# Filler matmuls on the tensor engine in the token-free final iterations of the ViT tower's group pipeline

A Trainium2 kernel in raw Bass, reviewed for correctness before it was run.

## The reference

~~~python
import numpy as np
import jax
import jax.numpy as jnp
def _softmax(x, axis=-1):
    return jax.nn.softmax(x, axis=axis)
def _gelu(x):
    return jax.nn.gelu(x, approximate=True)
def _silu(x):
    return jax.nn.silu(x)
def _sigmoid(x):
    return jax.nn.sigmoid(x)
def _layernorm(x, axis=-1, eps=1e-05):
    m = jnp.mean(x, axis=axis, keepdims=True)
    v = jnp.var(x, axis=axis, keepdims=True)
    return (x - m) / jnp.sqrt(v + eps)
def _scatter_add(tgt, idx, src, axis=0):
    return tgt.at[idx].add(src)
def _segment_sum(src, seg, n):
    return jax.ops.segment_sum(src, seg, n)
kernel_name = 'mk_vit_tower_d1_tok_img512_r4_b47b0b'
def setup_inputs(seed: int=0):
    np.random.seed(seed)
    _w = jnp.asarray
    def _rec_inputs():
        import jax
        import jax.numpy as jnp
        _rk = jax.random.key(seed)
        x = -0.000147625 + 0.999875 * jax.random.normal(jax.random.fold_in(_rk, 1), (128, 3, 224, 224), jnp.float32)
        return x
    x = _rec_inputs()
    def _L0_tok_setup():
        import jax, jax.numpy as jnp
        import numpy as np
        N_PATCHES = 8
        PATCH = 28
        C = 3
        IN_D = C * PATCH * PATCH
        HID = 128
        SEQ = N_PATCHES * N_PATCHES + 1
        def _positional_embedding(seq_len, dim):
            i = np.arange(seq_len)[:, None].astype(np.float32)
            j = np.arange(dim)[None, :].astype(np.float32)
            ang = i / np.power(100000.0, j / dim)
            pe = np.where(j % 2 == 0, np.sin(ang), np.cos(ang))
            return jnp.asarray(pe, dtype=jnp.float32)
        key = jax.random.key(seed)
        k1, k2, k3, k4 = jax.random.split(key, 4)
        B = 64
        X = jax.random.normal(k1, (B, C, 224, 224), dtype=jnp.float32)
        bound = 1.0 / np.sqrt(IN_D)
        W = jax.random.uniform(k2, (HID, IN_D), minval=-bound, maxval=bound, dtype=jnp.float32)
        b = jax.random.uniform(k3, (HID,), minval=-bound, maxval=bound, dtype=jnp.float32)
        class_token = jax.random.uniform(k4, (1, HID), dtype=jnp.float32)
        pos_embed = _positional_embedding(SEQ, HID)
        return {'X': X, 'W': W, 'b': b, 'class_token': class_token, 'pos_embed': pos_embed}
    _L0_tok_all = _L0_tok_setup()
    _L0_tok_in = {k: v for k, v in _L0_tok_all.items() if k in ('W', 'b', 'class_token', 'pos_embed')}
    del _L0_tok_all
    def _L0_attn_setup():
        import jax, jax.numpy as jnp
        import numpy as np
        L, B = (512, 8)
        SIZE, NUM_HEADS, QK, V, MAXPOS = (128, 4, 128, 256, 512)
        LN_EPS = 1e-05
        def _multihead_damped_ema(x, p_raw, a_raw, beta, gamma, omega):
            length = x.shape[0]
            residual = x * omega
            xT = jnp.transpose(x, (1, 2, 0))
            p = jax.nn.sigmoid(p_raw)
            q = 1.0 - p * jax.nn.sigmoid(a_raw)
            vander = jnp.arange(length, dtype=x.dtype)[None, None, :] * jnp.log(q)
            kernel = p * beta * jnp.exp(vander)
            scaling = gamma.shape[1] ** (-0.5)
            k = jnp.einsum('dhl,dh->dl', kernel, gamma * scaling)
            n = 2 * length
            out = jnp.fft.irfft(jnp.fft.rfft(xT, n=n) * jnp.fft.rfft(k, n=n), n=n)[..., :length]
            return jax.nn.relu(jnp.transpose(out, (2, 0, 1)) + residual)
        def _simple_rel_pos_bias(w, length, max_positions):
            rel = jnp.arange(length)[None, :] - jnp.arange(length)[:, None]
            return w[max_positions - 1 + rel]
        key = jax.random.key(seed)
        ks = jax.random.split(key, 16)
        n = lambda k, sh, s=0.02: jax.random.normal(k, sh, dtype=jnp.float32) * s
        return {'x': jax.random.normal(ks[0], (L, B, SIZE), dtype=jnp.float32), 'proj_v_w': n(ks[1], (V, SIZE)), 'proj_v_b': jnp.zeros((V,), jnp.float32), 'proj_mx_w': n(ks[2], (QK + V + 2 * SIZE, SIZE)), 'proj_mx_b': jnp.zeros((QK + V + 2 * SIZE,), jnp.float32), 'proj_h_w': n(ks[3], (SIZE, V)), 'proj_h_b': jnp.zeros((SIZE,), jnp.float32), 'qk_weight': n(ks[4], (2, QK)), 'qk_bias': jnp.zeros((2, QK), jnp.float32), 'damping_factor': n(ks[5], (SIZE, NUM_HEADS, 1), 0.2), 'decay_factor': n(ks[6], (SIZE, NUM_HEADS, 1), 0.2), 'ema_expansion': n(ks[7], (SIZE, NUM_HEADS, 1), 1.0), 'ema_kernel_proj': n(ks[8], (SIZE, NUM_HEADS), 1.0), 'ema_residual_w': n(ks[9], (SIZE,), 1.0), 'rel_pos_bias_w': n(ks[10], (2 * MAXPOS - 1,)), 'ln_w': jnp.ones((SIZE,), jnp.float32), 'ln_b': jnp.zeros((SIZE,), jnp.float32)}
    _L0_attn_all = _L0_attn_setup()
    _L0_attn_in = {k: v for k, v in _L0_attn_all.items() if k in ('proj_v_w', 'proj_v_b', 'proj_mx_w', 'proj_mx_b', 'proj_h_w', 'proj_h_b', 'qk_weight', 'qk_bias', 'damping_factor', 'decay_factor', 'ema_expansion', 'ema_kernel_proj', 'ema_residual_w', 'rel_pos_bias_w', 'ln_w', 'ln_b')}
    del _L0_attn_all
    def _L0_ffn_setup():
        import jax, jax.numpy as jnp
        import numpy as np
        B, T, D = (4, 2048, 128)
        E, F, CAP = (8, 512, 1024)
        key = jax.random.key(seed)
        ks = jax.random.split(key, 6)
        s = 0.02
        return {'x': jax.random.normal(ks[0], (B, T, D), dtype=jnp.float32), 'Wr': jax.random.normal(ks[1], (D, E), dtype=jnp.float32) * s, 'W1': jax.random.normal(ks[2], (E, D, F), dtype=jnp.float32) * s, 'b1': jax.random.normal(ks[3], (E, F), dtype=jnp.float32) * s, 'W2': jax.random.normal(ks[4], (E, F, D), dtype=jnp.float32) * s, 'b2': jax.random.normal(ks[5], (E, D), dtype=jnp.float32) * s}
    _L0_ffn_all = _L0_ffn_setup()
    _L0_ffn_in = {k: v for k, v in _L0_ffn_all.items() if k in ('Wr', 'W1', 'b1', 'W2', 'b2')}
    del _L0_ffn_all
    return {'x': x, 'L0_tok_W': _L0_tok_in['W'], 'L0_tok_b': _L0_tok_in['b'], 'L0_tok_class_token': _L0_tok_in['class_token'], 'L0_tok_pos_embed': _L0_tok_in['pos_embed'], 'L0_attn_proj_v_w': _L0_attn_in['proj_v_w'], 'L0_attn_proj_v_b': _L0_attn_in['proj_v_b'], 'L0_attn_proj_mx_w': _L0_attn_in['proj_mx_w'], 'L0_attn_proj_mx_b': _L0_attn_in['proj_mx_b'], 'L0_attn_proj_h_w': _L0_attn_in['proj_h_w'], 'L0_attn_proj_h_b': _L0_attn_in['proj_h_b'], 'L0_attn_qk_weight': _L0_attn_in['qk_weight'], 'L0_attn_qk_bias': _L0_attn_in['qk_bias'], 'L0_attn_damping_factor': _L0_attn_in['damping_factor'], 'L0_attn_decay_factor': _L0_attn_in['decay_factor'], 'L0_attn_ema_expansion': _L0_attn_in['ema_expansion'], 'L0_attn_ema_kernel_proj': _L0_attn_in['ema_kernel_proj'], 'L0_attn_ema_residual_w': _L0_attn_in['ema_residual_w'], 'L0_attn_rel_pos_bias_w': _L0_attn_in['rel_pos_bias_w'], 'L0_attn_ln_w': _L0_attn_in['ln_w'], 'L0_attn_ln_b': _L0_attn_in['ln_b'], 'L0_ffn_Wr': _L0_ffn_in['Wr'], 'L0_ffn_W1': _L0_ffn_in['W1'], 'L0_ffn_b1': _L0_ffn_in['b1'], 'L0_ffn_W2': _L0_ffn_in['W2'], 'L0_ffn_b2': _L0_ffn_in['b2']}
def reference(x, L0_tok_W, L0_tok_b, L0_tok_class_token, L0_tok_pos_embed, L0_attn_proj_v_w, L0_attn_proj_v_b, L0_attn_proj_mx_w, L0_attn_proj_mx_b, L0_attn_proj_h_w, L0_attn_proj_h_b, L0_attn_qk_weight, L0_attn_qk_bias, L0_attn_damping_factor, L0_attn_decay_factor, L0_attn_ema_expansion, L0_attn_ema_kernel_proj, L0_attn_ema_residual_w, L0_attn_rel_pos_bias_w, L0_attn_ln_w, L0_attn_ln_b, L0_ffn_Wr, L0_ffn_W1, L0_ffn_b1, L0_ffn_W2, L0_ffn_b2):
    import jax
    import jax.numpy as jnp
    def _L0_tok_ref(X, W, b, class_token, pos_embed):
        import jax, jax.numpy as jnp
        import numpy as np
        N_PATCHES = 8
        PATCH = 28
        C = 3
        IN_D = C * PATCH * PATCH
        HID = 128
        SEQ = N_PATCHES * N_PATCHES + 1
        def _positional_embedding(seq_len, dim):
            i = np.arange(seq_len)[:, None].astype(np.float32)
            j = np.arange(dim)[None, :].astype(np.float32)
            ang = i / np.power(100000.0, j / dim)
            pe = np.where(j % 2 == 0, np.sin(ang), np.cos(ang))
            return jnp.asarray(pe, dtype=jnp.float32)
        B = X.shape[0]
        patches = X.reshape(B, C, N_PATCHES, PATCH, N_PATCHES, PATCH)
        patches = patches.transpose(0, 2, 4, 1, 3, 5).reshape(B, N_PATCHES * N_PATCHES, IN_D)
        tokens = jnp.einsum('bpi,hi->bph', patches, W) + b
        cls = jnp.broadcast_to(class_token[None, :, :], (B, 1, HID))
        tokens = jnp.concatenate([cls, tokens], axis=1)
        return tokens * pos_embed[None, :, :]
    def _L0_attn_ref(x, proj_v_w, proj_v_b, proj_mx_w, proj_mx_b, proj_h_w, proj_h_b, qk_weight, qk_bias, damping_factor, decay_factor, ema_expansion, ema_kernel_proj, ema_residual_w, rel_pos_bias_w, ln_w, ln_b):
        import jax, jax.numpy as jnp
        import numpy as np
        L, B = (512, 8)
        SIZE, NUM_HEADS, QK, V, MAXPOS = (128, 4, 128, 256, 512)
        LN_EPS = 1e-05
        def _multihead_damped_ema(x, p_raw, a_raw, beta, gamma, omega):
            length = x.shape[0]
            residual = x * omega
            xT = jnp.transpose(x, (1, 2, 0))
            p = jax.nn.sigmoid(p_raw)
            q = 1.0 - p * jax.nn.sigmoid(a_raw)
            vander = jnp.arange(length, dtype=x.dtype)[None, None, :] * jnp.log(q)
            kernel = p * beta * jnp.exp(vander)
            scaling = gamma.shape[1] ** (-0.5)
            k = jnp.einsum('dhl,dh->dl', kernel, gamma * scaling)
            n = 2 * length
            out = jnp.fft.irfft(jnp.fft.rfft(xT, n=n) * jnp.fft.rfft(k, n=n), n=n)[..., :length]
            return jax.nn.relu(jnp.transpose(out, (2, 0, 1)) + residual)
        def _simple_rel_pos_bias(w, length, max_positions):
            rel = jnp.arange(length)[None, :] - jnp.arange(length)[:, None]
            return w[max_positions - 1 + rel]
        length, batch, size = x.shape
        res_in = x
        value = jax.nn.relu(x @ proj_v_w.T + proj_v_b)
        ema_out = _multihead_damped_ema(x, damping_factor, decay_factor, ema_expansion, ema_kernel_proj, ema_residual_w)
        base = ema_out @ proj_mx_w.T + proj_mx_b
        residual_weight = jax.nn.sigmoid(base[..., :size])
        qk_gates = jax.nn.relu(base[..., size:size + QK + V])
        intermediate = base[..., size + QK + V:]
        qk = qk_gates[..., :QK]
        att_gate = qk_gates[..., QK:]
        qkp = qk[..., None, :] * qk_weight + qk_bias
        query = jnp.transpose(qkp[:, :, 0], (1, 0, 2))
        key_t = jnp.transpose(qkp[:, :, 1], (1, 0, 2))
        val_t = jnp.transpose(value, (1, 0, 2))
        bias = _simple_rel_pos_bias(rel_pos_bias_w, length, MAXPOS)
        scaling = QK ** (-0.5)
        scores = jnp.einsum('bld,bmd->blm', query * scaling, key_t) + bias
        attn = jax.nn.softmax(scores.astype(jnp.float32), axis=-1).astype(scores.dtype)
        wout = jnp.einsum('blm,bmv->blv', attn, val_t)
        wout = jnp.transpose(wout, (1, 0, 2))
        h = jax.nn.relu(intermediate + wout * att_gate @ proj_h_w.T + proj_h_b)
        out = res_in + residual_weight * (h - res_in)
        mu = out.mean(axis=-1, keepdims=True)
        var = ((out - mu) ** 2).mean(axis=-1, keepdims=True)
        out = (out - mu) * jax.lax.rsqrt(var + LN_EPS) * ln_w + ln_b
        return out
    def _L0_ffn_ref(x, Wr, W1, b1, W2, b2):
        import jax, jax.numpy as jnp
        import numpy as np
        B, T, D = (4, 2048, 128)
        E, F, CAP = (8, 512, 1024)
        Bb, Tt, Dd = x.shape
        N = Bb * Tt
        C = min(CAP, N)
        x_flat = x.reshape(N, Dd)
        logits = x_flat @ Wr
        probs = jax.nn.softmax(logits, axis=0)
        vals, idx = jax.lax.top_k(probs.T, C)
        selected = x_flat[idx]
        h = jax.nn.gelu(jnp.einsum('ecd,edf->ecf', selected, W1) + b1[:, None, :], approximate=False)
        out_e = jnp.einsum('ecf,efd->ecd', h, W2) + b2[:, None, :]
        weighted = vals[..., None] * out_e
        output = jnp.zeros_like(x_flat).at[idx.reshape(-1)].add(weighted.reshape(-1, Dd))
        return output.reshape(Bb, Tt, Dd)
    h = _L0_tok_ref(x, L0_tok_W, L0_tok_b, L0_tok_class_token, L0_tok_pos_embed)
    h = h + _L0_attn_ref(_layernorm(h, axis=-1), L0_attn_proj_v_w, L0_attn_proj_v_b, L0_attn_proj_mx_w, L0_attn_proj_mx_b, L0_attn_proj_h_w, L0_attn_proj_h_b, L0_attn_qk_weight, L0_attn_qk_bias, L0_attn_damping_factor, L0_attn_decay_factor, L0_attn_ema_expansion, L0_attn_ema_kernel_proj, L0_attn_ema_residual_w, L0_attn_rel_pos_bias_w, L0_attn_ln_w, L0_attn_ln_b)
    h = h + _L0_ffn_ref(_layernorm(h, axis=-1), L0_ffn_Wr, L0_ffn_W1, L0_ffn_b1, L0_ffn_W2, L0_ffn_b2)
    return h
_drawn_inputs = setup_inputs
def setup_inputs(seed=0):
    import zlib
    import numpy as np
    out = dict(_drawn_inputs(seed))
    spreads = {'L0_attn_proj_v_b': (0.0, 0.8),
     'L0_attn_proj_mx_b': (0.0, 0.1),
     'L0_attn_proj_h_b': (0.0, 0.1),
     'L0_attn_qk_bias': (0.0, 2.0),
     'L0_attn_ln_w': (1.0, 0.2),
     'L0_attn_ln_b': (0.0, 0.1)}
    factors = {'L0_attn_proj_v_w': 8.0,
     'L0_attn_proj_h_w': 8.0,
     'L0_attn_qk_weight': 64.0,
     'L0_attn_damping_factor': 8.0,
     'L0_attn_decay_factor': 8.0,
     'L0_attn_rel_pos_bias_w': 64.0,
     'L0_ffn_Wr': 64.0,
     'L0_ffn_W1': 64.0,
     'L0_ffn_b1': 64.0,
     'L0_ffn_W2': 64.0,
     'L0_ffn_b2': 64.0}
    for name, (base, spread) in spreads.items():
        noise = np.random.default_rng([zlib.crc32(name.encode()), seed]).standard_normal(out[name].shape)
        drawn = base * np.exp(spread * noise) if base else spread * noise
        out[name] = jnp.asarray(drawn.astype(out[name].dtype))
    for name, factor in factors.items():
        out[name] = (out[name] * factor).astype(out[name].dtype)
    return out
~~~

## The kernel before

This version passed the check below.

Parts that the change does not touch are left out, as marked.

~~~python
import concourse.bass as bass
from concourse import mybir
from contextlib import ExitStack
class Count:
    def __init__(self, sem, per=1):
        self.sem = sem
        self.per = per
    def done(self, n, k=None):
        return self.sem, n * self.per + (self.per if k is None else k)
def begun(n):
    return not isinstance(n, int) or n >= 0
class Group:
    def __init__(self, row, g, u, tiles, position, parity):
        self.row = row
        self.g = g
        self.u = u
        self.tiles = tiles
        self.position = position
        self.parity = parity
        self.cols = tiles * 128
def vit_tower(nc, x, tok_w, tok_b, cls_token, pos_embed, proj_v_w, proj_v_b, proj_mx_w, proj_mx_b,
              proj_h_w, proj_h_b, qk_weight, qk_bias, damping, decay, ema_expansion, ema_proj,
# ... lines 23 to 26 left out
    ALU = mybir.AluOpType
    ACT = mybir.ActivationFunctionType
    AX = mybir.AxisListType
    ds = bass.ds
    B, C, IMG, _ = x.shape
    SEQ, D = pos_embed.shape
    NP = 8
    PATCH = IMG // NP
    V = proj_v_w.shape[0]
    VC = V // 128
    QK = qk_weight.shape[1]
    HEADS = damping.shape[1]
    MAXPOS = (rel_pos_w.shape[0] + 1) // 2
    E, _, FF = w1.shape
    FC = FF // 128
    CAP = 1024
    NTOK = B * SEQ
    EPS = 1e-5
    QSCALE = QK ** -0.5
    EMA_SCALE = HEADS ** -0.5
    ROW = D + E
    SPLIT = 13
    BLOCKS = SEQ // SPLIT
    KEYS = E * SPLIT
    NKEY = BLOCKS * B
    PADS = SEQ + 1
    STEPS = 14
    ROWS = C * PATCH
    EXTRA = ROWS // 2
    KROWS = ROWS + EXTRA
    REST = 9
    PASSES = PATCH - REST
    HALF = B // 2
    NCOL = HALF * NP
    CHUNK = 16
    CHUNKS = B // CHUNK
    CCOL = CHUNK * NP
    RAWW = CHUNK * IMG
    PLANEW = PASSES * NCOL
    STAGEW = REST * 2 * CCOL
    RING = 3
    ctx = ExitStack()
    with ctx:
        def sb(name, shape, dt=F32):
            return ctx.enter_context(nc.sbuf_tensor(name, shape, dt))
        def count(name, per=1):
            return Count(ctx.enter_context(nc.semaphore(name)), per)
        XS = sb("XS", [128, 2 * PLANEW + STAGEW + RING * RAWW])
        flat = XS[:, :]
        PL = flat[:, 0:2 * PLANEW].rearrange("p (h n) -> p h n", h=2)
        AREA = REST * NCOL
        ST = flat[:, 2 * PLANEW:2 * PLANEW + STAGEW]\
            .rearrange("p (a m j r) -> p a m j r", a=2, j=REST, r=2)
        RAW = flat[:, 2 * PLANEW + STAGEW:2 * PLANEW + STAGEW + RING * RAWW].rearrange("p (a n) -> p a n", a=RING)
        WT = sb("WT", [128, PASSES, D])
        ident = sb("ident", [128, 128])
        VT = sb("VT", [128, 120])
        WvT = sb("WvT", [128, V])
# ... lines 85 to 97 left out
        LG = sb("LG", [128, SEQ, E])
        tokT = sb("tokT", [128, NP, B])
        H = sb("H", [128, 2, 4, D])
        X = sb("X", [128, 4, D])
        XT = sb("XT", [128, 2, 512])
        Vv = sb("Vv", [128, 4, V])
        Y = sb("Y", [128, 2, 512])
        ET = sb("ET", [128, 2, 512])
        QKT = sb("QKT", [128, 512])
        QT = sb("QT", [128, 512])
        GT = sb("GT", [128, VC, 512])
        TH = sb("TH", [128, 512])
        S = sb("S", [128, 4, 128])
        PT = QKT
        G = sb("G", [128, VC, 512])
        HR = QT
        OT = X[:, :, :].rearrange("p t n -> p (t n)")
        O = sb("O", [128, 4, D])
        XR = sb("XR", [128, 4, D])
# ... lines 117 to 128 left out
        WN = slab1[:, 0:C * PATCH * PATCH]
        WP = slab1[:, 2352:2352 + PASSES * 128].rearrange("p (t k) -> p t k", t=PASSES)
# ... lines 131 to 134 left out
        VN = slab1[:, at + 2 * V + 640:at + 2 * V + 640 + D]
        relN = slab1[:, at + 2 * V + 640 + D:at + 2 * V + 640 + 2 * D]
        flip = slab1[:, at + 2 * V + 640 + 2 * D:at + 2 * V + 640 + 3 * D]
        WQ = slab1[:, at + 2 * V + 640 + 3 * D:at + 2 * V + 640 + 3 * D + REST * 128].rearrange("p (j k) -> p j k", j=REST)
        assert at + 2 * V + 640 + 3 * D + REST * 128 <= PLANEW
        def rest_weight(j):
            return G[0:ROWS, j // 4, 128 * (j % 4):128 * (j % 4) + 128] if j < 8 else XR[0:ROWS, 0, :]
        R_TOKB, R_BV, R_BMX, R_BH, R_QKW, R_QKB, R_OMEGA, R_B1, R_B2, R_POS, R_CLS = \
            0, 1, 3, 8, 9, 11, 13, 14, 46, 54, 119
        def vcol(n):
            return VT[:, n:n + 1]
        def area(rows, half, a, m0=0, m1=NCOL // 2):
            if a < 2:
                v = PL[rows, half, AREA * a:AREA * a + AREA].rearrange("p (m j r) -> p m j r", j=REST, r=2)
            else:
                v = PL[rows, half, 2 * AREA:PLANEW].rearrange("p (m j r) -> p m j r", j=1, r=2)
            return v[:, m0:m1]
        spot = [0]
        def view(cols, dt=F32):
            a = spot[0]
            words = cols if dt != BF16 else (cols + 1) // 2
            spot[0] += words
            v = flat[:, a:a + words]
            return v if dt == F32 else v.bitcast(dt)
        W1s = view(2 * FF).rearrange("p (a f) -> p a f", a=2)
        W2s = view(2 * FF).rearrange("p (a c d) -> p a c d", a=2, c=FC)
        OW = flat[:, spot[0]:spot[0] + 2 * 8 * D].rearrange("p (a k d) -> p a k d", a=2, k=8)
        HT = flat[:, spot[0] + 2 * 8 * D:spot[0] + 2 * 8 * D + 2 * FC * 512]            .rearrange("p (a f n) -> p a f n", a=2, f=FC)
# ... lines 163 to 186 left out
        MB = view(E)
        mpick = view(E)
        mkey = view(1)
        DB = view(E * SEQ).rearrange("p (e s) -> p e s", e=E)
        EX = view(E * SEQ).rearrange("p (e s) -> p e s", e=E)
        PR = view(E * SEQ).rearrange("p (s e) -> p s e", e=E)
        sums = view(E)
        IS = view(E)
        spare = spot[0]
        LT = view(E * SEQ).rearrange("p (e s) -> p e s", e=E)
        EQ = view(E * SEQ).rearrange("p (e s) -> p e s", e=E)
        CL = view(E * SEQ).rearrange("p (e s) -> p e s", e=E)
        CQ = view(E * SEQ).rearrange("p (e s) -> p e s", e=E)
# ... lines 200 to 203 left out
        HI = view(E * PADS, BF16).rearrange("p (e s) -> p e s", e=E)
        LO = view(E * PADS, BF16).rearrange("p (e s) -> p e s", e=E)
# ... lines 206 to 213 left out
        IX = view(32)
        IDX = view(E * 8, I32).rearrange("p (e k) -> p e k", e=E)
        XG = [view(8 * ROW).rearrange("p (k r) -> p k r", k=8) for _ in range(2)]
        XG.append(flat[:, spare:spare + 8 * ROW].rearrange("p (k r) -> p k r", k=8))
        XGT = view(2 * 512).rearrange("p (a n) -> p a n", a=2)
        YT = view(2 * 512).rearrange("p (a n) -> p a n", a=2)
# ... lines 220 to 225 left out
        bank = [ctx.enter_context(nc.psum_tensor(f"bank{n}", [128, 512], F32)) for n in range(8)]
        TOK = [bank[0], bank[1]]
        TB0, TB1 = bank[2], bank[3]
        VB = [bank[4], bank[5]]
        DB0, DB1 = bank[6], bank[7]
        rows_d = nc.dram_tensor("token_rows", [NTOK, ROW], F32, kind="Internal").ap()
# ... lines 232 to 295 left out
        def unit(it):
            return 5.0 ** (6 - it % 7) * (1.0 if it < 7 else 2.0 ** -16)
        PARTS = ((0, 2), (2, E))
        CLS = Group(0, 0, None, 1, 0, 0)
        LAST = 2 * NP
        def first(gr):
            return isinstance(gr.g, int) and gr.g == 1
        def final(gr):
            return isinstance(gr.g, int) and gr.g == LAST
        def group(row, u):
            g = 2 * row + 1 + u
            return Group(row, g, u, 4, 4 * g - 3, 1 - u)
        SLOT = ["C 0 3", "w 0", "T a", "U b", "C 0 0", "Z b", "P b", "N a", "K 0", "X a", "E a", "C 0 1", "C 0 2",
                "W 0", "O b", "C 1 3", "w 1", "C 1 0", "A a", "H b", "C 1 1", "C 1 2", "W 1", "V a", "C 2 3", "w 2",
                "J b", "L b", "C 2 0", "C 2 1", "C 2 2", "W 2", "c a", "Y b", "C 3 3", "w 3", "d a", "F a", "M b",
                "D a", "I a", "C 3 0", "C 3 1", "C 3 2", "W 3", "v a", "Q b", "K 1", "S a", "R b"]
        AHEAD = 3
        DIRECT = range(3, CHUNKS)
        def passes_of(n):
            return PATCH if n in DIRECT else PASSES
        def passes_till(n):
            return sum(passes_of(m) for m in range(n))
        def shifted(n):
            return len([m for m in range(n % 2, n, 2) if m not in DIRECT])
        def chunk_of(i, u, place):
            if i == 0:
                return AHEAD + 4 * u + place if 4 * u + place <= CHUNKS - AHEAD else CHUNKS * NP
            return CHUNKS * i + 4 * u + 1 + place
        def slot(i, u, a, b, tokens):
            keep = []
            for entry in SLOT:
                s, *w = entry.split()
                if s == "K":
                    if tokens and u == 1:
                        keep.append((s, (int(w[0]), i)))
                elif s in "CWw":
                    n = chunk_of(i, u, int(w[0]))
                    if tokens and n < CHUNKS * NP:
                        keep.append((s, (n, *(int(v) for v in w[1:]))))
                else:
                    gr = a if w[0] == "a" else b
                    if gr:
                        keep.append((s, (gr,)))
            return keep
        block = ctx.enter_context(nc.Block())
        def run(eng, stages, tokens_at=None, last=True):
            def iteration(i, slots, tokens):
                for u, (a, b) in enumerate(slots):
                    for s, w in slot(i, u, a, b, tokens):
                        if s in stages:
                            stages[s](*w)
                        if tokens_at and tokens and s not in "KCWw":
                            tokens_at(s, i, a, u)
                    if tokens_at and tokens:
                        tokens_at("end", i, a, u)
            def pair(i):
                return (group(i - 1, 0), group(i - 2, 1)), (group(i - 1, 1), group(i - 1, 0))
            iteration(0, ((CLS, None), (None, None)), True)
            iteration(1, ((group(0, 0), CLS), (group(0, 1), group(0, 0))), True)
            for i in range(2, NP):
                iteration(i, pair(i), True)
            if last:
                iteration(NP, pair(NP), False)
                iteration(NP, ((None, group(NP - 1, 1)),), False)
        @block.sync
        def _(sp):
            def rows_of(k, hy, c):
                return x[CHUNK * k:CHUNK * k + CHUNK, c, ds(hy * PATCH, PATCH), :].rearrange("b p w -> p b w")
            def raw(n, c):
                return RAW[c:ROWS:C, n % RING, :].rearrange("p (b w) -> p b w", b=CHUNK)
            def load_chunk(n):
                if n < CHUNKS * NP:
                    for c in range(C):
                        sp.dma_start(raw(n, c), rows_of(n % CHUNKS, n // CHUNKS, c)).then_inc(load[n % RING].sem, 16)
            def stage_W(n):
                sp.wait_ge(*copied.done(n))
                sp.wait_ge(*staged.done(n))
                sp.sem_inc(passed_sp.sem, 1)
                load_chunk(n + RING)
            load_chunk(0)
            sp.dma_start(WN, tok_w).then_inc(w_loaded.sem, 16)
            for n in range(1, RING):
                load_chunk(n)
            for n in range(AHEAD):
                stage_W(n)
            def stage_M(gr):
                sp.wait_ge(*dve_M.done(gr.g, 3))
                sp.dma_start(out[:, ds(gr.position, gr.tiles), :], O[:, 0:gr.tiles, :]).then_inc(out_stored.sem, 16)
            def stage_R(gr):
                sp.wait_ge(*dve_Q.done(gr.g))
                sp.sem_inc(passed_sp.sem, 1)
                sp.dma_start(rows_v[:, ds(gr.position, gr.tiles), 0:D], XR[:, 0:gr.tiles, :]).then_inc(row_stored.sem, 16)
            run(sp, {"W": stage_W, "M": stage_M, "R": stage_R}, last=False)
            def load_experts(h, e):
                sp.dma_start(W1s[:, h, :], w1[ds(e, 1), :, :].rearrange("e d f -> d (e f)")).then_inc(w_in[h].sem, 16)
                sp.dma_start(W2s[:, h, :, :], w2[ds(e, 1), :, :].rearrange("e (c f) d -> f (e c) d", f=128))\
                    .then_inc(w_in[h].sem, 16)
            sp.wait_ge(*pe_tok.done(CHUNKS * NP - 1))
            for h in range(2):
                load_experts(h, h)
            for gr in (group(NP - 2, 1), group(NP - 1, 0), group(NP - 1, 1)):
                stage_M(gr)
                stage_R(gr)
# ... lines 399 to 407 left out
        def _(pool):
            pool.memset(ident[:, :], 0.0)
            pool.memset(flip, 0.0)
            pool.memset(neghalf[:, :], -0.5).then_inc(pool_c.sem, 1)
            pool.wait_ge(*pool_c.done(0))
            pool.affine_select(out=ident[:, :], in_=ident[:, :], compare_op=ALU.not_equal, fill=1.0, base=0,
                               pattern=[[-1, 128]], channel_multiplier=1)
            pool.affine_select(out=flip, in_=flip, compare_op=ALU.not_equal, fill=1.0, base=-127,
# ... lines 416 to 430 left out
            def later_constants():
                pool.wait_ge(*pe_tok.done(CHUNKS * NP - 1))
                pool.memset(ones, 1.0)
                pool.memset(low, 1.0)
# ... lines 435 to 440 left out
                pool.memset(begin[:, 1, 2:4], -0.5 * 2.0 ** -16)
                pool.iota(digit, pattern=[[1, 4]], base=1, channel_multiplier=0, allow_small_or_imprecise_dtypes=True)
                pool.iota(io32, pattern=[[0, PADS // 2], [1, 32], [0, 2]], base=0, channel_multiplier=0,
                          allow_small_or_imprecise_dtypes=True)
                pool.iota(ioP, pattern=[[1, PADS]], base=0, channel_multiplier=0, allow_small_or_imprecise_dtypes=True)
                pool.iota(iob, pattern=[[0, 1]], base=0, channel_multiplier=1, allow_small_or_imprecise_dtypes=True)\
                    .then_inc(pool_c.sem, 1)
                pool.wait_ge(*pool_c.done(1))
# ... lines 449 to 475 left out
            def stage_C(n, piece):
# ... lines 477 to 480 left out
                if begun(n - 2):
                    if n - 2 in DIRECT:
                        pool.wait_ge(*pe_tok.done(n - 2))
                    else:
                        pool.wait_ge(*extras[n % 2].done(shifted(n - 2)))
                    pool.sem_inc(passed.sem, 1)
# ... lines 487 to 489 left out
            def stage_w(n):
# ... lines 491 to 497 left out
                for a in range(2):
                    pool.dma_start(area(slice(ROWS, KROWS), k // 4, a, m0, m0 + CCOL // 2),
                                 ST[EXTRA * a:EXTRA * a + EXTRA, n % 2, :, :, :]).then_inc(extras[n % 2].sem, 16)
            for n in range(AHEAD):
# ... lines 502 to 526 left out
            def scatter(e, half):
                if e and half == 0:
                    pool.wait_ge(*scattered.done(e - 1))
                pool.wait_ge(*dve_ow.done(2 * e + half))
# ... lines 531 to 550 left out
        def _(act):
# ... lines 552 to 554 left out
            for v, row, n in vectors:
                src = v.rearrange("(a n) -> a n", n=128) if len(v.shape) == 1 else \
                    v.rearrange("a (k n) -> (a k) n", n=128)
                act.dma_start(VN[row:row + n, :], src).then_inc(v_loaded.sem, 16)
# ... lines 559 to 588 left out
            def evacuate(n, dst, src):
                act.wait_ge(*pe_pro.done(n))
                act.activation(dst, src, ACT.Copy).then_inc(pro_evac.sem, 1)
            wt = WT[:, :, :].rearrange("p t k -> p (t k)")
            first_copy(0)
            evacuate(0, VT[:, :], bank[5][:, 0:120])
# ... lines 595 to 599 left out
            for n in range(4):
                evacuate(3 + n, wt[0:KROWS, 512 * n:512 * n + 512], bank[n][0:KROWS, :])
            evacuate(7, wt[0:KROWS, 2048:2304], bank[4][0:KROWS, 0:256])
            evacuate(7, wt[0:ROWS, 2304:2432], bank[4][0:ROWS, 256:384])
            act.wait_ge(*c_loaded.done(0))
# ... lines 605 to 738 left out
        def _(dve):
# ... lines 740 to 879 left out
            def stage_J(gr):
                n, p = gr.cols, gr.parity
                if gr.g == LAST - 1:
                    dve.wait_ge(*pe_tok.done(CHUNKS * NP - 1))
                    dve.tensor_reduce(pick, ident[:, 0:KEYS].rearrange("p (c e) -> p e c", e=E), AX.X, ALU.add)\
                        .then_inc(picked.sem, 1)
                dve.wait_ge(*pool_H.done(gr.g))
# ... lines 887 to 889 left out
                dve.wait_ge(*dve_H.done(gr.g, 1))
                dve.wait_ge(*pe_X.done(gr.g if final(gr) else gr.g + 1))
                dve.scalar_tensor_tensor(out=OT[:, 0:n], in0=HR[:, 0:n], scalar=0.5, in1=XT[:, p, 0:n],
                                         op0=ALU.mult, op1=ALU.add).then_inc(dve_H.sem, 1)
            def stage_Y(gr):
                dve.wait_ge(*act_L.done(gr.g))
                if begun(gr.g - 2):
                    dve.wait_ge(*pool_L.done(gr.g - 2))
                dve.wait_ge(*dve_T.done(gr.g if final(gr) else gr.g + 1))
                statistics(lambda t: O[:, t, :], mvB, dve_L, gr, 1)
            def stage_M(gr):
# ... lines 901 to 926 left out
            EARLY = SEQ - 4
# ... lines 928 to 949 left out
            J, BEG = digit[0:KEYS, :], begin[0:KEYS, :, :]
            CA, AW, BS, TM = cand[0:KEYS, :], away[0:KEYS, :], base[0:KEYS, :], times[0:KEYS, :]
# ... lines 952 to 954 left out
            for it in range(STEPS):
# ... lines 956 to 959 left out
                dve.wait_ge(*cand_ready.done(it))
                keys = key if it < 7 else key2
                for j in range(2):
                    last = dve.tensor_scalar(seen[0:KEYS, j, :], keys[0:KEYS, :], CA[:, j:j + 1], 0.0, ALU.is_lt, ALU.add,
                                             accum_out=cnt[0:KEYS, j:j + 1])
                last.then_inc(cnt_d.sem, 1)
                if k == 0:
                    dve.tensor_copy(AW, BEG[:, it // 7, :]).then_inc(away_ready.sem, 1)
                else:
                    digits(AW, TM4, AW, it - 1).then_inc(away_ready.sem, 1)
                dve.wait_ge(*away_ready.done(it))
# ... lines 971 to 1006 left out
            CB = bank[2][:, 256:256 + E]
# ... lines 1008 to 1104 left out
            for n in range(1, 2 * E):
                e, half = divmod(n, 2)
                if n > 1:
                    result(n - 1, 1 - half, (n - 1) // 2)
                if half and e + 3 < E:
                    token_index(e + 3)
                if not half and e + 2 < E:
                    index_lists(e + 2)
                if n > 1:
                    weigh(n - 1, 1 - half, (n - 1) // 2 % 2, (n - 1) // 2)
                if half and e + 1 < E:
                    values(e + 1)
                if half and e + 4 < E:
                    one_hots(e + 4)
            result(2 * E - 1, 1, E - 1)
            weigh(2 * E - 1, 1, 1, E - 1)
        @block.tensor
        def _(pe):
            pe.wait_ge(*const_ready.done(0))
            pe.wait_ge(*v_loaded.done(0))
            pe.wait_ge(*m_loaded.done(0))
            pe.transpose(bank[5][:, 0:120], VN[0:120, :], ident[0:120, 0:120])
            for k in range(VC):
                last = pe.transpose(bank[5][:, 128 + 128 * k:256 + 128 * k], WvN[:, k, :], ident[:, :])
            last.then_inc(pe_pro.sem, 1)
            for k in range(4):
                last = pe.transpose(bank[6][:, 128 * k:128 * k + 128], WmN[:, k, :], ident[:, :])
            last.then_inc(pe_pro.sem, 1)
            pe.transpose(bank[7][:, 0:128], WmN[:, 4, :], ident[:, :])
            for k in range(VC):
                last = pe.transpose(bank[7][:, 128 + 128 * k:256 + 128 * k], WhN[:, 128 * k:128 * k + 128], ident[:, :])
            last.then_inc(pe_pro.sem, 1)
            pe.wait_ge(*wp_ready.done(0))
            for n in range(4):
                for k in range(4):
                    last = pe.transpose(bank[n][0:KROWS, 128 * k:128 * k + 128], WP[:, 4 * n + k, 0:KROWS], ident[:, :])
                last.then_inc(pe_pro.sem, 1)
            for k in range(2):
                pe.transpose(bank[4][0:KROWS, 128 * k:128 * k + 128], WP[:, 16 + k, 0:KROWS], ident[:, :])
            pe.transpose(bank[4][0:ROWS, 256:384], WP[:, 18, 0:ROWS], ident[:, :]).then_inc(pe_pro.sem, 1)
            pe.wait_ge(*c_loaded.done(0))
            pe.wait_ge(*pro_evac.done(4))
            pe.matmul(bank[7][:, 384:512], flip, relN, start=True, stop=True).then_inc(pe_pro.sem, 1)
            pe.wait_ge(*pro_evac.done(2))
            pe.wait_ge(*wq_ready.done(0))
            for h, (b, j0, j1, c0) in enumerate(((5, 0, 4, 0), (6, 4, 8, 0), (2, 8, 9, 0))):
                if b == 2:
                    pe.wait_ge(*pro_evac.done(7))
                for j in range(j0, j1):
                    last = pe.transpose(bank[b][0:ROWS, c0 + 128 * (j - j0):c0 + 128 * (j - j0) + 128], WQ[:, j, 0:ROWS], ident[:, :])
                last.then_inc(pe_pro.sem, 1)
            pe.wait_ge(*pro_evac.done(11))
            pe.wait_ge(*consts_done.done(0))
            STREAM = [(n, t) for n in range(CHUNKS * NP) for t in range(passes_of(n))]
            def token_pass(p):
                n, t = STREAM[p]
                i, k = divmod(n, CHUNKS)
                half, m0, c0 = k // 4, CCOL // 2 * (k % 4), CCOL * (k % 4)
                if t == 0:
                    pe.wait_ge(*copied.done(n))
                    if n in DIRECT:
                        pe.wait_ge(*staged.done(n))
                    else:
                        pe.wait_ge(*extras[n % 2].done(shifted(n)))
                    if k % 4 == 0 and begun(i - 1):
                        pe.wait_ge(*dve_K[half].done(i - 1))
                rows = slice(0, KROWS if t < 2 * REST and n not in DIRECT else ROWS)
                if t < PASSES:
                    weights, pixels = WT[rows, t, :], area(rows, half, t // REST, m0, m0 + CCOL // 2)[:, :, t % REST, :]
                else:
                    weights, pixels = rest_weight(t - PASSES), ST[rows, n % 2, :, t - PASSES, :]
                ins = pe.matmul(TOK[half][:, c0:c0 + CCOL], weights, pixels, start=(t == 0), stop=(t == passes_of(n) - 1))
                if t == passes_of(n) - 1:
                    ins.then_inc(pe_tok.sem, 1)
            FILL = {"T": 15, "P": 4, "V": 15, "L": 21, "D": 4, "I": 17}
            FILL_CLS = {"T": 2, "X": 3, "V": 4, "D": 5, "I": 6}
            place = [0]
            def tokens_until(n, end):
                while n and place[0] < end:
                    token_pass(place[0])
                    place[0] += 1
                    n -= 1
            def tokens_after(s, i, a, u):
                end = passes_till(CHUNKS * i + 4 * u + (4 if i or u else 6))
                if a is CLS and s in FILL_CLS:
                    tokens_until(end, passes_till(FILL_CLS[s]))
                elif s == "end":
                    tokens_until(end, end)
                elif a is not CLS:
                    tokens_until(FILL.get(s, 0), end)
            tokens_until(PASSES, PASSES)
            pe.wait_ge(*pro_evac.done(14))
            def tile(t, gr, n):
                return t[:, 128 * n:128 * n + 128]
            def stage_T(gr):
                if first(gr):
                    pe.wait_ge(*act_T.done(0))
                elif begun(gr.g - 2):
                    pe.wait_ge(*act_Q.done(gr.g - 2))
                if gr.u == 0:
                    for half in range(2):
                        pe.wait_ge(*dve_K[half].done(gr.row))
                for t in range(gr.tiles):
                    last = pe.transpose(tile(TB0, gr, t), tokT[:, (gr.u or 0) * 4 + t, :], ident[:, :])
                last.then_inc(pe_T.sem, 1)
            def stage_X(gr):
                pe.wait_ge(*dve_N.done(gr.g))
                if first(gr):
                    pe.wait_ge(*act_X.done(0))
                elif begun(gr.g - 2):
                    pe.wait_ge(*act_R.done(gr.g - 2))
                for t in range(gr.tiles):
                    last = pe.transpose(tile(TB1, gr, t), X[:, t, :], ident[:, :])
                last.then_inc(pe_X.sem, 1)
            def stage_V(gr):
                pe.wait_ge(*act_X.done(gr.g))
                xt = XT[:, gr.parity, :]
                for k in range(2):
                    if begun(gr.g - 1):
                        pe.wait_ge(*dve_O.done(gr.g - 1, k + 1))
                    if gr.tiles == 1:
                        last = pe.matmul(VB[k][:, 0:128], xt[:, 0:128], WvT[:, 128 * k:128 * k + 128],
                                         start=True, stop=True)
                    else:
                        for t in range(2):
                            a = 128 * (2 * k + t)
                            last = pe.matmul(VB[k][:, V * t:V * t + V], xt[:, a:a + 128], WvT[:, :],
                                             start=True, stop=True)
                    last.then_inc(pe_V.sem, 1)
            def stage_D(gr):
# ... lines 1235 to 1237 left out
                if begun(gr.g - 1):
                    pe.wait_ge(*dve_S.done(gr.g - 1, 1))
                pe.matmul(DB0[:, 0:n], WmT[:, 1, :], et, start=True, stop=True).then_inc(pe_D.sem, 1)
                if begun(gr.g - 1):
                    pe.wait_ge(*act_H.done(gr.g - 1))
                pe.matmul(DB1[:, 0:n], WmT[:, 2, :], et, start=True, stop=True).then_inc(pe_D.sem, 1)
            def stage_I(gr):
                n = gr.cols
                et = ET[:, gr.parity, 0:n]
                pe.wait_ge(*act_D.done(gr.g, 1))
                pe.matmul(DB0[:, 0:n], WmT[:, 3, :], et, start=True, stop=True).then_inc(pe_D.sem, 1)
                pe.wait_ge(*act_D.done(gr.g, 2))
                pe.matmul(DB1[:, 0:n], WmT[:, 0, :], et, start=True, stop=True).then_inc(pe_D.sem, 1)
            def stage_S(gr):
                pe.wait_ge(*act_A.done(gr.g))
                pe.wait_ge(*act_D.done(gr.g, 3))
                for t in range(gr.tiles):
                    last = pe.matmul(tile(DB0, gr, t), tile(QT, gr, t), tile(QKT, gr, t), start=True, stop=True)
                last.then_inc(pe_S.sem, 1)
            def stage_P(gr):
                pe.wait_ge(*dve_Z.done(gr.g))
                pe.wait_ge(*(act_Q.done(gr.g - 1) if final(gr) else act_T.done(gr.g + 1)))
                for t in range(gr.tiles):
                    last = pe.transpose(tile(TB0, gr, t), S[:, t, :], ident[:, :])
                last.then_inc(pe_P.sem, 1)
            def stage_O(gr):
                pe.wait_ge(*act_P.done(gr.g))
                for c in range(VC):
                    pe.wait_ge(*dve_V.done(gr.g))
                    for t in range(gr.tiles):
                        last = pe.matmul(tile(VB[c], gr, t), Vv[:, t, 128 * c:128 * c + 128],
                                         tile(PT, gr, t), start=True, stop=True)
                    last.then_inc(pe_O.sem, 1)
            def stage_H(gr):
                n = gr.cols
                pe.wait_ge(*act_D.done(gr.g, 4))
                pe.matmul(DB1[:, 0:n], WmT[:, 4, :], ET[:, gr.parity, 0:n], start=True, stop=False)
                for c in range(VC):
                    pe.wait_ge(*dve_O.done(gr.g, c + 1))
                    last = pe.matmul(DB1[:, 0:n], WhT[:, c, :], G[:, c, 0:n], start=False, stop=(c == VC - 1))
                last.then_inc(pe_H.sem, 1)
            def stage_L(gr):
                pe.wait_ge(*dve_H.done(gr.g))
                pe.wait_ge(*(act_R.done(gr.g - 1) if final(gr) else act_X.done(gr.g + 1)))
                for t in range(gr.tiles):
                    last = pe.transpose(tile(TB1, gr, t), tile(OT, gr, t), ident[:, :])
                last.then_inc(pe_L.sem, 1)
            def stage_Q(gr):
                pe.wait_ge(*dve_Q.done(gr.g))
                pe.wait_ge(*act_P.done(gr.g))
                for t in range(gr.tiles):
                    last = pe.transpose(tile(TB0, gr, t), XR[:, t, 0:D], ident[:, :])
                last.then_inc(pe_Q.sem, 1)
            def stage_R(gr):
                pe.wait_ge(*act_Q.done(gr.g))
                pe.wait_ge(*act_L.done(gr.g))
                for t in range(gr.tiles):
                    last = pe.matmul(TB1[:, E * t:E * t + E], X2T[:, t, :], Wr[:, :], start=True, stop=True)
                last.then_inc(pe_R.sem, 1)
                if gr.g == LAST - 1:
                    pe.wait_ge(*dve_K[0].done(NP - 1))
                    pe.wait_ge(*act_R.done(LAST - 3))
                    for j in range(BLOCKS - 1):
                        last = pe.transpose(bank[0][0:KEYS, 128 * j:128 * j + 128],
                                            LG[:, SPLIT * j:SPLIT * j + SPLIT, :].rearrange("p s e -> p (s e)"), ident[:, :])
                    last.then_inc(keys_T.sem, 1)
            run(pe, {"T": stage_T, "X": stage_X, "V": stage_V, "D": stage_D, "I": stage_I, "S": stage_S, "P": stage_P,
                     "O": stage_O, "H": stage_H, "L": stage_L, "Q": stage_Q, "R": stage_R}, tokens_after)
            pe.wait_ge(*max_part.done(0))
            pe.transpose(bank[2][0:E, 0:128], mpart, ident[:, :]).then_inc(max_T.sem, 1)
            pe.wait_ge(*dve_K[1].done(NP - 1))
            pe.wait_ge(*act_R.done(LAST))
            pe.transpose(bank[1][0:KEYS, 0:128], LG[:, SPLIT * (BLOCKS - 1):SEQ, :].rearrange("p s e -> p (s e)"), ident[:, :]).then_inc(keys_T.sem, 1)
            pe.wait_ge(*max_all.done(0))
            pe.transpose(bank[2][:, 128:128 + E], mall[0:E, :].to_broadcast([E, 128]), ident[0:E, 0:E])\
                .then_inc(max_B.sem, 1)
            pe.wait_ge(*pool_f.done(0))
            for it in range(STEPS):
                pe.wait_ge(*cnt_d.done(it))
                pe.wait_ge(*cnt_a.done(it))
                pe.matmul(bank[3][0:KEYS, 0:4], blk, cnt, start=True, stop=True).then_inc(cnt_summed.sem, 1)
                if it == 8:
                    pe.wait_ge(*w_in[0].done(0))
                if 8 <= it < STEPS - 1:
                    pe.matmul(bank[6][:, :], ident[:, :], W1s[:, 0, :], start=True, stop=True)
                if it == 3:
                    pe.wait_ge(*sums_ready.done(0))
                    pe.matmul(bank[4][:, 0:E], ones, sums, start=True, stop=True).then_inc(sums_B.sem, 1)
            pe.wait_ge(*cut_ready.done(0))
            pe.transpose(bank[2][:, 256:256 + KEYS], cut[0:KEYS, :].bitcast(F32).to_broadcast([KEYS, 128]),
                         ident[0:KEYS, 0:KEYS]).then_inc(cut_B.sem, 1)
            def offsets(part):
                a, b = PARTS[part]
                off = bank[4 + 3 * part]
                pe.wait_ge(*scanned.done(part))
                pe.matmul(off[:, 16 + a:16 + b], low, CL[:, a:b, SEQ - 1], start=True, stop=True)
                pe.matmul(off[:, 32 + a:32 + b], low, CQ[:, a:b, SEQ - 1], start=True, stop=False)
                pe.matmul(off[:, 32 + a:32 + b], ones, CL[:, a:b, SEQ - 1], start=False, stop=True)\
                    .then_inc(offset.sem, 1)
            def compact(e):
# ... lines 1338 to 1350 left out
            def rows_in(n, half, e):
# ... lines 1352 to 1354 left out
                for k in range(4):
                    last = pe.transpose(bank[1][:, 128 * k:128 * k + 128], XG[e % 3][:, 4 * half + k, 0:D], ident[:, :])
                last.then_inc(pe_gt.sem, 1)
            def hidden(n, half, h, j):
                pe.wait_ge(*w_in[h].done(j))
                pe.wait_ge(*act_gt.done(n))
                for f in range(FC):
                    if begun(n - 1):
                        pe.wait_ge(*act_hid.done(n - 1, f + 1))
                    pe.matmul(bank[3 + f][:, :], W1s[:, h, 128 * f:128 * f + 128], XGT[:, half, :],
                              start=True, stop=True).then_inc(pe_hid.sem, 1)
            def result(n, half, h):
                if n:
                    pe.wait_ge(*dve_y.done(n - 1))
                else:
                    pe.wait_ge(*slots.done(1))
                for f in range(FC):
# ... lines 1372 to 1375 left out
            def rows_out(n, half):
# ... lines 1377 to 1379 left out
                for k in range(4):
                    last = pe.transpose(bank[2][:, 128 * k:128 * k + 128], YT[:, half, 128 * k:128 * k + 128],
                                        ident[:, :])
                last.then_inc(pe_yt.sem, 1)
            def warm(n):
                for _ in range(n):
                    pe.matmul(bank[6][:, :], ident[:, :], W1s[:, 0, :], start=True, stop=True)
            offsets(0)
            warm(5)
# ... lines 1389 to 1401 left out
            for n in range(1, 2 * E):
# ... lines 1403 to 1406 left out
                if n + 1 < 2 * E:
                    rows_in(n + 1, 1 - half, (n + 1) // 2)
                if half and e + 3 < E:
                    compact(e + 3)
                if not half and e + 2 < E:
                    spread_lists(e + 2)
                if n > 1:
# ... lines 1414 to 1416 left out
_INS = ['x', 'L0_tok_W', 'L0_tok_b', 'L0_tok_class_token', 'L0_tok_pos_embed', 'L0_attn_proj_v_w',
# ... lines 1418 to 1422 left out
def kernel(**inputs):
# ... lines 1424 to 1428 left out
    for name in _INS:
        a = np.ascontiguousarray(inputs[name])
        arrays[f"in_{name}"] = a
        args.append(nc.dram_tensor(f"in_{name}", a.shape, mybir.dt.from_np(a.dtype), kind="ExternalInput").ap())
    shape = (inputs['x'].shape[0],) + tuple(inputs['L0_tok_pos_embed'].shape)
    out = nc.dram_tensor("out_0", shape, mybir.dt.float32, kind="ExternalOutput").ap()
# ... lines 1435 to 1438 left out
~~~

## The change

In iterations 0 to 7 the tensor engine fills the waits between group stages with patch-embedding passes. In iteration `NP` no token work is left, so the engine would idle while it waits for other engines. The change calls the fill hook there too and issues a fixed number of matmuls after chosen stages, from resident weights and the identity into the free token bank `TOK[1]`. Nobody reads their result; they are there to keep the array busy so that its clock stays up for the real matmuls.

~~~diff
--- before.py
+++ after.py
@@ -343,11 +343,11 @@
                 for u, (a, b) in enumerate(slots):
                     for s, w in slot(i, u, a, b, tokens):
                         if s in stages:
                             stages[s](*w)
-                        if tokens_at and tokens and s not in "KCWw":
+                        if tokens_at and s not in "KCWw":
                             tokens_at(s, i, a, u)
-                    if tokens_at and tokens:
+                    if tokens_at:
                         tokens_at("end", i, a, u)
             def pair(i):
                 return (group(i - 1, 0), group(i - 2, 1)), (group(i - 1, 1), group(i - 1, 0))
             iteration(0, ((CLS, None), (None, None)), True)
@@ -1183,9 +1183,15 @@
                 while n and place[0] < end:
                     token_pass(place[0])
                     place[0] += 1
                     n -= 1
+            UNREAD = {"T": 12, "P": 3, "V": 8, "L": 18, "I": 4}
+            UNREAD_LAST = {"P": 3, "H": 12, "L": 36}
             def tokens_after(s, i, a, u):
+                if i == NP:
+                    for _ in range((UNREAD if a else UNREAD_LAST).get(s, 0)):
+                        pe.matmul(TOK[1][:, 0:128], WT[0:KROWS, 0, :], ident[0:KROWS, :], start=True, stop=True)
+                    return
                 end = passes_till(CHUNKS * i + 4 * u + (4 if i or u else 6))
                 if a is CLS and s in FILL_CLS:
                     tokens_until(end, passes_till(FILL_CLS[s]))
                 elif s == "end":
~~~

## The check

The check is the build for the chip, then a run in the instruction-level simulator with its race detector on. The run must end, and the outputs must be finite and agree with the reference within bounds. The ways it can end:

A. it passes
B. a data race: two accesses to the same memory (SBUF, PSUM or DRAM) that nothing orders, a PSUM bank conflict among them
C. a semaphore race: a wait that different increments can meet, or an increment or clear that is not ordered with a wait and can change what the wait sees
D. deadlock or hang: instructions wait on each other for ever, whether the build finds the cycle, the simulator stops, or the run times out
E. NaN or inf turns up in an output or on the way
F. wrong values: finite, but they differ from the reference by more than the check allows
G. a read of memory that was never written or still holds another tile's data, or an access out of bounds
H. the build refuses the kernel: no space, an operand or instruction that the hardware rules do not allow, or a check of the builder such as low-precision accumulation
I. the chip stops the program with an error

## The review, before the run

**What is issued.** `iteration(NP, pair(NP), False)` runs two slots with `a` set. Each adds 12+3+8+18+4 = 45 matmuls after T, P, V, L and I. The final `iteration(NP, ((None, group(NP - 1, 1)),), False)` has `a` None and adds 3+12+36 = 51 after P, H and L. The total is 141. `"end"` and all other stages fall to `.get(s, 0)`, and a `Group` object is truthy.

For i < NP, `tokens` was always True, so dropping it from the test changes nothing there. The early `return` keeps `passes_till` from being called with chunks past 64.

**TOK[1] against DVE's read of the last token half (most risk).** The last real data in bank 1 is row 7, half 1, evacuated by stage K.
- The first hook call in iteration NP comes after `"T a"` of `group(NP-1, 0)`, because C, w, W and K entries are dropped when `tokens` is False.
- That `stage_T` has `gr.u == 0` and executes `pe.wait_ge(*dve_K[half].done(gr.row))` for both halves with row = 7 = NP-1.
- This is the same guard that `token_pass` uses before it overwrites the bank. So the read of bank 1 has completed before the first filler, and every later filler follows in PE order.

**Open accumulation in bank 1.** A filler with `start=True` clears the written bits of the bank, so no group may be open there. At the end of i=7, u=1, `end = passes_till(56+4+4) = passes_till(64)`, and `tokens_until(end, end)` drains the stream. Every chunk has then met its `stop`.

**Next users of bank 1.** The next visible use is `pe.transpose(bank[1][0:KEYS, 0:128], ...)` after the run, on the same engine and signalled by `keys_T`. Matmuls complete in order, as the Trainium skill's page "TensorE: Matmul & The Clock Gate" states, so that increment also covers the fillers. Unsignalled matmuls overwriting one bank already occur in `warm` and in the STEPS loop. The `LAST - 1` branch of `stage_R` transposes into `bank[0]`, a different bank. Before the change the final transpose waited only on `dve_K[1].done(NP - 1)` for this bank, so no other consumer was expected in between.

**Operands.**
- `WT` is its own `sb("WT", ...)`, not part of `XS`. Expert weights and later constants go into views of `flat`, which SP and Pool overwrite after `pe_tok.done(CHUNKS * NP - 1)`. The fillers read none of `flat`.
- `WT[0:126, 0, :]` was written by `evacuate(3, wt[0:KROWS, ...])`. PE has since waited for `pro_evac.done(11)` and `done(14)`, and token passes use the same slice.
- `ident` is constant and is used in transposes to the end of the kernel.

**Shapes.** The stationary operand is [126, 128], the moving operand [126, 128] and the output [128, 128] fp32, all starting at partition 0. That fits one bank and repeats forms already in the kernel.

**Semaphores and hangs.** The fillers carry no increment and no wait, so every count stays as it was. PE only becomes later by bounded work. Waits elsewhere are on counts, so the delay does not alter their order.

**PSUM conflicts.** Group stages in iteration NP use banks 2 to 7, plus bank 0 for the key transposes. Nothing visible touches bank 1 from another engine in that window.

**Numerics.** The products are finite weights times identity, and the bank is overwritten before its next read. Output values do not depend on the fillers.

**Least trust.** The omitted lines come first: some late buffer could live inside `WT`, or another engine's `run` call could pass a `tokens_at`. The visible late buffers are all `view(...)` or slices of `flat`, and `tokens_after` is local to the tensor block and passed only in `run(pe, ...)`. Second is the dependence on `stage_T` being the first hook, which `SLOT` confirms.

Chances: A 94%, B 3%, C 0.5%, D 0.5%, E 0.3%, F 0.7%, G 0.4%, H 0.5%, I 0.1%.

Forecast: A

## The result

The version passed the check. It also gave the right result on a Trainium2 chip.

## An earlier try

An earlier version of this change read memory that it had not written, or went out of bounds:

~~~text
RuntimeError: Attempt to read data for sbuf tensor WT (id: 7) accessed memory that's partially uninitialized
~~~

From that version to this one:

~~~diff
--- before.py
+++ after.py
@@ -1183,19 +1183,19 @@
                 while n and place[0] < end:
                     token_pass(place[0])
                     place[0] += 1
                     n -= 1
             UNREAD = {"T": 12, "P": 3, "V": 8, "L": 18, "I": 4}
             UNREAD_LAST = {"P": 3, "H": 12, "L": 36}
             def tokens_after(s, i, a, u):
                 if i == NP:
                     for _ in range((UNREAD if a else UNREAD_LAST).get(s, 0)):
-                        pe.matmul(TOK[1][:, 0:128], WT[:, 0, :], ident[:, :], start=True, stop=True)
+                        pe.matmul(TOK[1][:, 0:128], WT[0:KROWS, 0, :], ident[0:KROWS, :], start=True, stop=True)
                     return
                 end = passes_till(CHUNKS * i + 4 * u + (4 if i or u else 6))
                 if a is CLS and s in FILL_CLS:
                     tokens_until(end, passes_till(FILL_CLS[s]))
                 elif s == "end":
                     tokens_until(end, end)
                 elif a is not CLS:
                     tokens_until(FILL.get(s, 0), end)
             tokens_until(PASSES, PASSES)
~~~

## Which parts matter

Each of these was run through the same check:

- the change without its part at lines 347 to 349 (from `if tokens_at and tokens and s not in "KCWw":`) of the kernel before: passed the check
- the change without its part at lines 1187 to 1188 (from `def tokens_after(s, i, a, u):`) of the kernel before: was refused by the build ("IndexError: list index out of range /   line 348, in iteration: tokens_at(s, i, a, u) /   line 1194, in tokens_after: tokens_until(FILL.get(s, 0), end)")

## Why

**What is added.** In iteration `NP` the tensor engine issues 45 extra matmuls in each of two slots and 51 in the last, 141 in all. Each writes `TOK[1][:, 0:128]`, reads `WT[0:KROWS, 0, :]` and `ident[0:KROWS, :]`, and carries no wait and no increment. Semaphore counts are therefore unchanged.

**Written extent of `WT`: the place that did break.** `ROWS` is 3 × 28 = 84, `EXTRA` is 42 and `KROWS` is 126, while `sb("WT", [128, PASSES, D])` has 128 partitions. The first slice is filled by `evacuate(3 + n, wt[0:KROWS, 512 * n:512 * n + 512], bank[n][0:KROWS, :])`, so partitions 126 and 127 stay unwritten. The earlier try read `WT[:, 0, :]`, and the simulator refused it as "partially uninitialized". That no one reads the product did not help.

The operand edit, `0:KROWS` on both sides, is the only difference from that try to the passing version. Slice 18 would need a still narrower bound, since it is written by `wt[0:ROWS, 2304:2432]`; a filler from there with `0:KROWS` should fail in the same way (not run).

**The early `return`.** With the hook also called in iteration `NP`, the old body would go on asking for token passes. After iteration 7 the stream is drained: `end` is `passes_till(56 + 4 + 4)`, all 64 chunks, or 59 × 19 + 5 × 28 = 1261 passes. In iteration 8 the T stage would ask for `passes_till(68)` = 1337, and `STREAM[p]` has no entry 1261. The run without the `i == NP` branch shows it: the build ends with "IndexError: list index out of range" under `tokens_until(FILL.get(s, 0), end)`.

The run without the hook hunk also passed. In that run `tokens` is False in iteration `NP`, so the hook and the fillers are never reached. This fits the fillers having no part in the result.

**Bank 1 against the last token read.** Row 7's second half sits in `TOK[1]` until stage K evacuates it. In `SLOT`, `"T a"` is the first entry kept in iteration `NP`. Its stage runs before the hook and executes `pe.wait_ge(*dve_K[half].done(gr.row))` for both halves with row 7. Every filler follows that wait in the tensor engine's order. Moving a filler ahead of it would leave nothing visible between the filler and the read (not run).

**Bank 1 afterwards.** The drained stream has issued each chunk's `stop`, so no accumulation group is open when a filler's `start=True` arrives. The next visible writer is the same engine's transpose into `bank[1][0:KEYS, 0:128]`, which overwrites the region it signals. The `stage_R` branch for `LAST - 1` uses `bank[0]`.

**Not settled.** Some readers of bank 1 are in lines left out, so the race-detector pass, not the printed text, closes that part. No timing is shown, so whether the fillers help speed is open.

## On a chip

The version also gave the right result on a Trainium2 chip, so a wrong value did not show in that run. A simulator pass says nothing of whether 141 fillers keep the array's clock up: the Trainium skill's "TensorE: Matmul & The Clock Gate" says the clock depends on recent activity, and no timing or trace is shown.

## The review in hindsight

The forecast was right. The deciding steps were finding that `"T a"` comes first in iteration `NP` and waits on both `dve_K` halves of row 7, and reading the written extent of the operand: "`WT[0:126, 0, :]` was written by `evacuate(3, wt[0:KROWS, ...])`". That second line is exactly where the earlier try failed, by taking all 128 partitions.

One step was true but stopped short of the danger. The review says the early `return` "keeps `passes_till` from being called with chunks past 64". Calling `passes_till` there is harmless: it only adds up pass counts. The break comes later, at `n, t = STREAM[p]` in `token_pass`, as the build's IndexError fits.

The review put its least trust in aliasing of `WT` and in another engine passing `tokens_at`. In the runs shown, what broke was the partition bound and the early exit.

## What to carry to other kernels

A matmul whose result nobody reads still reads its operands: slice them to the partitions that the code really wrote, not to the tile's full height. When a hook starts to be called in extra trips, work out each index it forms there with real numbers, since a finished stream has no next entry. For a filler that writes a reused PSUM bank, find the wait that stands before the first filler in that engine's order and check that it covers the bank's last access by another engine; then check that the next such access waits until the last filler is done.
